# A change to a kernel

A Trainium2 kernel in raw Bass. Each change is traced through the code before it is run; then its result is given, and at the end why.

## The inputs

The reference program's inputs, by name, type and shape:

~~~text
x: float32 [8, 256, 256]
cond_1024: float32 [8, 256]
ctx_1024: float32 [8, 77, 256]
mask_BxS2_bf1: bool [8, 77]
mask_SxS_bk0: bool [256, 256]
L0_xcond_adaLN_W: float32 [256, 2304]
L0_xcond_adaLN_b: float32 [2304]
L0_xcond_norm1_w: float32 [256]
L0_xcond_qkv_W: float32 [256, 768]
L0_xcond_attn_out_W: float32 [256, 256]
L0_xcond_normc_w: float32 [256]
L0_xcond_cq_W: float32 [256, 256]
L0_xcond_ck_W: float32 [256, 256]
L0_xcond_cv_W: float32 [256, 256]
L0_xcond_co_W: float32 [256, 256]
L0_xcond_norm2_w: float32 [256]
L0_xcond_mlp_W1: float32 [256, 1024]
L0_xcond_mlp_b1: float32 [1024]
L0_xcond_mlp_W2: float32 [1024, 256]
L0_xcond_mlp_b2: float32 [256]
L1_xcond_w_ada: float32 [256, 2304]
L1_xcond_b_ada: float32 [2304]
L1_xcond_w_qkv: float32 [256, 768]
L1_xcond_b_qkv: float32 [768]
L1_xcond_w_so: float32 [256, 256]
L1_xcond_b_so: float32 [256]
L1_xcond_w_q: float32 [256, 256]
L1_xcond_b_q: float32 [256]
L1_xcond_w_kv: float32 [256, 512]
L1_xcond_b_kv: float32 [512]
L1_xcond_w_co: float32 [256, 256]
L1_xcond_b_co: float32 [256]
L1_xcond_w_m1: float32 [256, 2048]
L1_xcond_b_m1: float32 [2048]
L1_xcond_w_m2: float32 [1024, 256]
L1_xcond_b_m2: float32 [256]
L2_xcond_W_mod: float32 [256, 1536]
L2_xcond_b_mod: float32 [1536]
L2_xcond_W_qkv: float32 [256, 768]
L2_xcond_b_qkv: float32 [768]
L2_xcond_W_proj: float32 [256, 256]
L2_xcond_b_proj: float32 [256]
L2_xcond_W_qc: float32 [256, 256]
L2_xcond_b_qc: float32 [256]
L2_xcond_W_kvc: float32 [256, 512]
L2_xcond_b_kvc: float32 [512]
L2_xcond_W_cproj: float32 [256, 256]
L2_xcond_b_cproj: float32 [256]
L2_xcond_W_mlp1: float32 [256, 1024]
L2_xcond_b_mlp1: float32 [1024]
L2_xcond_W_mlp2: float32 [1024, 256]
L2_xcond_b_mlp2: float32 [256]
L3_xcond_ln_gamma: float32 [256]
L3_xcond_ln_beta: float32 [256]
L3_xcond_Wq: float32 [256, 256]
L3_xcond_Wk: float32 [256, 256]
L3_xcond_Wv: float32 [256, 256]
L3_xcond_router_W: float32 [768, 3]
L3_xcond_router_b: float32 [3]
L3_xcond_e_w1: float32 [3, 768, 512]
L3_xcond_e_b1: float32 [3, 512]
L3_xcond_e_w2: float32 [3, 512, 256]
L3_xcond_e_b2: float32 [3, 256]
L3_xcond_gate_w1: float32 [768, 256]
L3_xcond_gate_b1: float32 [256]
L3_xcond_gate_w2: float32 [256, 256]
L3_xcond_gate_b2: float32 [256]
L3_xcond_out_w: float32 [256, 256]
L3_xcond_out_b: float32 [256]
~~~

## The kernel

This version passes the check below. Parts that the changes do not touch are left out, as marked.

~~~python
from contextlib import ExitStack
import concourse.bass as bass
from concourse import mybir
ALU = mybir.AluOpType
ACT = mybir.ActivationFunctionType
F32 = mybir.dt.float32
U8 = mybir.dt.uint8
I32 = mybir.dt.int32
AX_X = mybir.AxisListType.X
P = 128
B, S, D = 8, 256, 256
SC = 77
SCP = 96
H, HD = 16, 16
CT = D // P
QT = S // P
HPT = P // HD
PAIR = 2
TURNS = B // PAIR
HID = 4 * D
HT_N = HID // P
E_N, RH = 3, 512
M3 = E_N * RH // P + CT
NEG = -3.4028234663852886e38
TAKEN = -3.0e38
SCALE = HD ** -0.5
SCALE3 = D ** -0.5
EPS = (1e-5, 1e-6, 1e-6, 1e-5)
SHIFT = 64
W_EVEN, W_ODD = 8192, 12288
SELF = {0: (2, 2), 1: (4, 1), 2: (2, 2)}
CROSS = (4, 1)
def groups(hg):
    return QT * H // hg
class Mark:
    def __init__(self, sem, per):
        self.sem, self.per, self.credit = sem, per, max(per)
    def base(self, l):
        return self.credit + TURNS * sum(self.per[:l])
    def of(self, l, i, k):
        return i * self.per[l] + (self.base(l) + k)
    def before(self, l, i, k):
        return i * self.per[l] + (self.base(l) - self.per[l] + k)
TURN_LAG = 2
SUM_LAG = 4
SPREAD_AT, VALUES_AT, OUT_AT = 2, SUM_LAG - 1, SUM_LAG
TURN_AT = (((8, 6), (6, 6), (8, 6)), (10, 9, 10))
RES_LAG, STAT_LAG, NORM_LAG = 0, 0, 1
def ends(l):
    a, c = NSELF[l] // 2, NCROSS // 2
    return [a, 2 * a, 2 * a + c, 2 * a + 2 * c]
def between(l):
    e = ends(l)
    at = {x + SPREAD_AT: [("DC" if k > 1 else "DS", k % 2)] for k, x in enumerate(e)}
    for j in range(PAIR):
        for d, name in ((VALUES_AT, "VC"), (OUT_AT, "O"), (TURN_AT[0][l][j], "T1"), (TURN_AT[0][l][j] + 1, "QC")):
            at.setdefault(e[j] + d, []).append((name, j))
    for d, name in ((OUT_AT, "OC"), (TURN_AT[1][l], "T2")):
        at.setdefault(e[2] + d, []).append((name, 0))
    return at
def tail(l):
    m = [f"M{x}" for x in range(HT_N if l == 1 else HT_N // 2)]
    first = [(x, 0) for x in m]
    if l == 1:
        first[5:5] = [("T2", 1)]
    else:
        first[4:4] = [("T2", 1)]
    first[1:1] = [("OC", 1)]
    return first + [("MO", 0)] + [(x, 1) for x in m] + [("MO", 1)]
def projection_uses(l):
    both = lambda *names: [(n, j, o) for j in range(PAIR) for n, o in names]
    if l < 3:
        uses = both(("T0", "A"))
        uses += both(("K", "A" if l == 0 else "V"), ("Q", "A"), ("V0", "V"))
        owner = {"DS": "A", "DC": "A", "VC": "A", "O": "V", "T1": "A", "QC": "A", "OC": "V", "T2": "A", "MO": "V"}
        rest = [x for step in sorted(between(l)) for x in between(l)[step]] + tail(l)
        uses += [(n, j, owner.get(n, "V" if l == 1 else "A")) for n, j in rest]
    else:
        uses = both(("T0", "A"), ("VC", "A"))
        uses += both(("Q", "A")) + both(("S", "A")) + both(("PT", "A"))
        uses += both(("EV", "A")) + both(("RL", "A")) + both(("RT", "V"))
        uses += both(*[(f"M{m}", "A") for m in range(M3 // 2)])
        uses += both(*[(f"E{e}", "V") for e in range(E_N)])
        uses += both(("GO", "V")) + both(("RR", "A")) + both(("OUT", "V"))
    return uses
NSELF = [PAIR * groups(SELF[l][0]) for l in range(3)]
NCROSS = PAIR * groups(CROSS[0])
NG = [n + NCROSS for n in NSELF] + [0]
USES = [projection_uses(l) for l in range(4)]
INDEX = [{(n, j): k for k, (n, j, _) in enumerate(u)} for u in USES]
ORDER = [[sum(x[2] == u[k][2] for x in u[:k + 1]) for k in range(len(u))] for u in USES]
COUNT = {o: [sum(x[2] == o for x in u) for u in USES] for o in "AV"}
NLN = (3, 3, 3, 1)
def by_vector(l, n):
    return n % 2 == 1 and not (l == 1 and n >= NSELF[l])
VECTORS = [("L0_xcond_norm1_w", 2), ("L0_xcond_normc_w", 2), ("L0_xcond_norm2_w", 2), ("L0_xcond_mlp_b1", 8),
           ("L1_xcond_b_qkv", 6), ("L1_xcond_b_q", 2), ("L1_xcond_b_kv", 4), ("L1_xcond_b_m1", 16),
           ("L2_xcond_b_qkv", 6), ("L2_xcond_b_qc", 2), ("L2_xcond_b_kvc", 4), ("L2_xcond_b_mlp1", 8),
           ("L3_xcond_ln_gamma", 2), ("L3_xcond_ln_beta", 2), ("L3_xcond_e_b1", 12), ("L3_xcond_gate_b1", 2)]
ROW, NROW = {}, 0
# ... lines 101 to 103 left out
NPRE = [(9 * D + 511) // 512, (9 * D + 511) // 512, (6 * D + 511) // 512]
ROWS_IN = [sum(NPRE[:l + 1]) for l in range(3)]
PRE_MODS = 1 + ROWS_IN[2] + 3
PRE_RAW = PRE_MODS + 3
PRE_ALL = PRE_RAW + 3
KEY_BANKS = CT * ((B * SC + 511) // 512)
KEYS_IN = [PRE_ALL - ROWS_IN[2] + (l + 1) * KEY_BANKS for l in range(4)]
PRE_LOADS = 2 + len(VECTORS) + 3 + 6
FIRST = 8
DVE_LINKS = (170, 296, 36, 32)
def mod_rows(KM, l):
    n = (0, 9 * D, 18 * D, 24 * D)
    return KM[0:B].rearrange("p j c h s -> p (j c h s)")[:, n[l]:n[l + 1]]
def padded(VP, j, t, n):
    return VP[0:n, j, t].rearrange("p h e (u d) -> p h (e u) d", d=HD)[:, :, 0:4:3, :]
def V3(VP, j):
    return VP[0:SCP, j, 0].rearrange("p h e w -> p (h e w)")[:, 0:D]
LINKS = {}
PRE_DVE_VAR = 2 * B + 1
PRE_DVE_CTX = PRE_DVE_VAR + 4 + B
def build(nc, a, out):
    A = lambda l, n: a[f"L{l}_xcond_{n}"]
    with ExitStack() as ctx:
        def sb(name, shape, dt=F32):
            return ctx.enter_context(nc.sbuf_tensor(name, shape, dt))
        def sem(name):
            return ctx.enter_context(nc.semaphore(name))
        X = sb("X", [P, B, QT, D])
        w_even = sb("w_even", [P, W_EVEN])
        w_odd = sb("w_odd", [P, W_ODD])
        KM = sb("KM", [P, PAIR, CT, HPT, S])
# ... lines 135 to 138 left out
        hT = sb("hT", [P, PAIR, CT, S])
        qT = sb("qT", [P, PAIR, CT, S])
        kT = sb("kT", [P, PAIR, CT, S])
        VP = sb("VP", [P, PAIR, QT, HPT, 2, 32])
# ... lines 143 to 146 left out
        kcT = sb("kcT", [P, CT, B * SC])
        cs = sb("cs", [P, PAIR, CT, SCP])
        mods = sb("mods", [P, 3, 12, B])
        cols = sb("cols", [P, PAIR, 12])
# ... lines 151 to 189 left out
        scratch = nc.dram_tensor("gate_rows", [3, B, 3 * D], F32, kind="Internal").ap()
        bank = [ctx.enter_context(nc.psum_tensor(f"bank{n}", [P, 512], F32)) for n in range(8)]
        pj, ps, pt, po = bank[0:2], bank[2:5], bank[5:7], bank[7]
        s_in = sem("inputs_landed")
        s_ada = [sem(f"ada_landed{l}") for l in range(3)]
# ... lines 195 to 210 left out
        credited = []
        def mark(name, per):
            m = Mark(sem(name), tuple(per))
            credited.append(m)
            return m
        full = mark("projection_bank_full", [len(u) for u in USES])
        emptied = {"A": mark("bank_emptied_by_scalar", COUNT["A"]), "V": mark("bank_emptied_by_vector", COUNT["V"])}
# ... lines 218 to 220 left out
        rope_ready = mark("rope_done", [4, 0, 0, 0])
        scored = mark("scores_ready", NG)
        maxed = mark("max_ready", NG)
        exped = mark("exp_ready", NG)
# ... lines 225 to 238 left out
        def region(buf, at, *shape):
            n = 1
            for s in shape:
                n *= s
            v = buf[:, at:at + n]
            if len(shape) == 2:
                v = v.rearrange("p (k n) -> p k n", n=shape[1])
            elif len(shape) == 3:
                v = v.rearrange("p (e k n) -> p e k n", k=shape[1], n=shape[2])
            return v
        def lay(buf, items):
            got, at = {}, 0
            for name, *shape in items:
                n = 1
                for s in shape:
                    n *= s
                got[name] = region(buf, at, *shape)
                at += n
            assert at <= buf.shape[1], (at, buf.shape)
            return got
        common = lambda kv, m1: [("qkv", CT, 3 * D), ("so", CT, D), ("cq", CT, D), *kv, ("co", CT, D), ("m1", CT, m1), ("m2", HT_N, D)]
        W = [lay(w_even, common([("ck", CT, D), ("cv", CT, D)], HID)),
# ... lines 261 to 264 left out
        ADA_N = (9 * D, 9 * D, 6 * D)
        WA = lay(w_odd, [("0", CT, ADA_N[0]), ("1", CT, ADA_N[1]), ("2", CT, ADA_N[2])])
# ... lines 267 to 269 left out
        LOADS = [
            [("qkv", "qkv_W"), ("so", "attn_out_W"), ("cq", "cq_W"), ("ck", "ck_W"), ("cv", "cv_W"), ("co", "co_W"), ("m1", "mlp_W1"), ("m2", "mlp_W2")],
            [("qkv", "w_qkv"), ("so", "w_so"), ("cq", "w_q"), ("ckv", "w_kv"), ("co", "w_co"), ("m1", "w_m1"), ("m2", "w_m2")],
            [("qkv", "W_qkv"), ("so", "W_proj"), ("cq", "W_qc"), ("ckv", "W_kvc"), ("co", "W_cproj"), ("m1", "W_mlp1"), ("m2", "W_mlp2")],
        ]
        LOADED = [16 * len(x) for x in LOADS] + [16 * 11]
        BROWS = [["mlp_b2"], ["b_so", "b_co", "b_m2"], ["b_proj", "b_cproj", "b_mlp2"], ["e_b2", "gate_b2", "out_b"]]
        BROW_AT = [{2: 0}, {0: 0, 1: 1, 2: 2}, {0: 0, 1: 1, 2: 2}]
        BROW_N = [16 * len(x) for x in BROWS]
        VC = lambda l, name: ROW[f"L{l}_xcond_{name}"]
        BK = {1: VC(1, "b_qkv") + 2, 2: VC(2, "b_qkv") + 2}
        BV = {(1, 0): VC(1, "b_qkv") + 4, (2, 0): VC(2, "b_qkv") + 4, (1, 1): VC(1, "b_kv") + 2, (2, 1): VC(2, "b_kvc") + 2}
        BKC = {1: VC(1, "b_kv"), 2: VC(2, "b_kvc")}
        B1 = {0: VC(0, "mlp_b1"), 1: VC(1, "b_m1"), 2: VC(2, "b_mlp1")}
        MOD = {0: [(0, 1, 2), (3, 4, 5), (6, 7, 8)], 1: [(0, 1, 2), (3, 4, 5), (6, 7, 8)], 2: [(0, 1, 2), None, (3, 4, 5)]}
        def wait_full(eng, l, i, name, j):
            eng.wait_ge(full.sem, full.of(l, i, INDEX[l][name, j] + 1))
        def wait_taken(eng, l, i, name, j):
            k = INDEX[l][name, j]
            m = emptied[USES[l][k][2]]
            eng.wait_ge(m.sem, m.of(l, i, ORDER[l][k]))
        def wait_free(eng, l, i, name, j, *needs):
            k = INDEX[l][name, j]
            last = k - 2 if k >= 2 else max(x for x in range(len(USES[l])) if x % 2 == k % 2)
            owner = USES[l][last][2]
            least = {owner: ORDER[l][last] - (0 if k >= 2 else emptied[owner].per[l])}
            for n in needs:
                x = INDEX[l][n, j]
                owner = USES[l][x][2]
                least[owner] = max(ORDER[l][x], least.get(owner, ORDER[l][x]))
            for owner, k_ in least.items():
                eng.wait_ge(emptied[owner].sem, emptied[owner].of(l, i, k_))
            return pj[k % 2]
        def bank_of(l, name, j):
            return pj[INDEX[l][name, j] % 2]
        def wait_group(eng, m, l, i, n, start=0):
            if n >= start:
                eng.wait_ge(m.sem, m.of(l, i, n - start + 1))
            else:
                eng.wait_ge(m.sem, m.before(l, i, m.per[l] + n - start + 1))
        def wait_copied(eng, l, i, n):
            g = n % NG[l]
            m = copied[by_vector(l, g)]
            k = sum(by_vector(l, x) == by_vector(l, g) for x in range(g + 1))
            eng.wait_ge(m.sem, m.of(l, i, k) if n >= 0 else m.before(l, i, k))
        def hold(eng):
            eng.sem_inc(s_held[eng is vector_engine[0]], 1)
        def parts(l, n):
            cross = n >= NSELF[l]
            hg, kts = CROSS if cross else SELF[l]
            g, per = n - NSELF[l] * cross, H // hg
            return cross, g // (QT * per), g // per % QT, g % per * hg, hg, kts, SCP if cross else kts * P, SCP if cross else P
        def layer_done(eng, l):
            eng.drain().then_inc(s_phase, 1)
            eng.wait_ge(s_phase, 5 * (l + 1))
        def hidden(j, l):
            if l == 3:
                return KM[:, j].rearrange("p c h s -> p (c h) s")
            buf = probs if j == 0 else probsT
            return buf[:, :, :].rearrange("p a (b s) -> p (a b) s", s=S)
        block = ctx.enter_context(nc.Block())
        @block.sync
        def _(sp):
            sp.dma_start(crow, a["cond_1024"]).then_inc(s_in, 16)
            ctx_tok = stage[0:SC, 0:B * D].rearrange("p (b d) -> p b d", b=B)
            sp.dma_start(ctx_tok, a["ctx_1024"].rearrange("b s d -> s b d")).then_inc(s_in, 16)
            vst = hT[:, 0, 0, 0:P]
            for n, k in VECTORS:
                r = ROW[n]
                v = a[n]
                if len(v.shape) == 2:
                    v = v.rearrange("e n -> (e n)")
                sp.dma_start(vst[r:r + k, :], v.rearrange("(k p) -> k p", p=P)).then_inc(s_in, 16)
            for l, n in enumerate(("adaLN_b", "b_ada", "b_mod")):
                sp.dma_start(mod_rows(KM, l), A(l, n).rearrange("(o n) -> o n", o=1).to_broadcast([B, ADA_N[l]])).then_inc(s_in, 16)
            for l, n in enumerate(("adaLN_W", "w_ada", "W_mod")):
                sp.dma_start(WA[str(l)], kp(A(l, n))).then_inc(s_ada[l], 16)
                if l == 0:
                    sp.dma_start(X[:, :, :, :].rearrange("p b t d -> p (b t) d"), a["x"].rearrange("b (t p) d -> p (b t) d", p=P)).then_inc(s_in, 16)
                    sp.dma_start(maskSw[:, :].rearrange("p (t k) -> p t k", t=QT), a["mask_SxS_bk0"].rearrange("(t p k) -> p t k", p=P, t=QT)).then_inc(s_in, 16)
                    sp.dma_start(maskCw[:, :], a["mask_BxS2_bf1"].rearrange("(o k) -> o k", o=1).to_broadcast([P, B * SC // 4])).then_inc(s_in, 16)
                    sp.dma_start(cosT[:, :], a["rope_cos"]).then_inc(s_in, 16)
                    sp.dma_start(sinT[:, :], a["rope_sin"]).then_inc(s_in, 16)
                    sp.dma_start(rb[:, :], A(3, "router_b").rearrange("(e o) -> e o", o=1)).then_inc(s_in, 16)
            for name, src in LOADS[0]:
                sp.dma_start(W[0][name], kp(A(0, src))).then_inc(s_w[0], 16)
            for l in range(3):
                sp.wait_ge(s_rows, ROWS_IN[l])
                for n, m in enumerate(MOD[l]):
                    g = (m or MOD[l][0])[2]
                    sp.dma_start(scratch[l, :, n * D:(n + 1) * D], mod_rows(KM, l)[:, g * D:(g + 1) * D]).then_inc(s_gates_out, 16)
            sp.wait_ge(s_gates_out, 16 * 9)
            sp.drain().then_inc(s_phase, 1)
            sp.wait_ge(s_phase, 5)
            for l in range(4):
                r = 0
                for n in BROWS[l]:
                    v = A(l, n)
                    if n == "e_b2":
                        sp.dma_start(brow[:, 0:E_N, :], v.rearrange("(o e) n -> o e n", o=1).to_broadcast([P, E_N, D])).then_inc(s_brow, 16)
                        r += E_N
                    else:
# ... lines 372 to 397 left out
                else:
                    sp.wait_ge(s_pre_empty, KEYS_IN[l])
                    with sp.Fori(0, TURNS) as i:
# ... lines 401 to 404 left out
                        for j in range(PAIR):
                            if l == 0:
                                sp.wait_ge(rope_ready.sem, rope_ready.of(l, i, 2 * j + 1))
                            else:
                                wait_taken(sp, l, i, "K", j)
                            for h in range(HPT):
                                sp.dma_start(KM[HD * h:HD * (h + 1), j, :, h, :], kT[HD * h:HD * (h + 1), j, :, :]).then_inc(keys_in[j].sem, 16)
                        for j in range(PAIR):
                            wait_group(sp, scored, l, i, (j + 1) * NSELF[l] // 2 - 1)
                            for h in range(HPT):
                                sp.dma_start(KM[HD * h:HD * (h + 1), j, :, h, 0:SC],
                                             kcT[HD * h:HD * (h + 1), :, bass.ds((i * PAIR + j) * SC, SC)]).then_inc(keys_in[j].sem, 16)
                if l < 3:
                    layer_done(sp, l + 1)
        @block.gpsimd
        def _(pool):
# ... lines 421 to 436 left out
            for j in range(PAIR):
                nc.gpsimd.memset(KM[:, j].rearrange("p c h s -> p (c h s)"), 0.0).then_inc(s_const, 1)
            pool.drain().then_inc(s_phase, 1)
            pool.wait_ge(s_phase, 5)
            def inverse(l, i, k):
                pool.wait_ge(var_ready.sem, var_ready.of(l, i, k + 1))
                nc.gpsimd.tensor_tensor(rstd[:, k % 2, :], ve[:, k % 2, :], mhalf[:, 0:QT], ALU.pow).then_inc(rstd_ready.sem, 1)
# ... lines 444 to 459 left out
            def turn(l, i, more):
                for j in range(PAIR):
                    pick(l, i, j)
                for k in range(2, 2 * NLN[l]):
                    inverse(l, i, k)
                if more:
                    for k in range(PAIR):
                        inverse(l, i + 1, k)
            for l in range(4):
# ... lines 469 to 473 left out
                with pool.Fori(0, TURNS - 1) as i:
                    turn(l, i, True)
                turn(l, TURNS - 1, False)
                if l < 3:
                    layer_done(pool, l + 1)
        @block.tensor
        def _(pe):
            uses = [0]
            def pre_bank():
                u = uses[0]
                uses[0] += 1
                if 1 <= u - 2 <= ROWS_IN[2]:
                    pe.wait_ge(s_rows, u - 2)
                elif u >= 2:
                    pe.wait_ge(s_pre_empty, max(1, u - 1 - ROWS_IN[2]))
                return pj[u % 2]
            def mm(dst, pairs):
                for n, (x, y) in enumerate(pairs):
                    last = nc.tensor.matmul(dst, x, y, start=(n == 0), stop=(n == len(pairs) - 1))
                return last
            pe.wait_ge(s_in, 16 * PRE_LOADS)
            pe.wait_ge(s_const, 2)
            b_ = pre_bank()
            for c in range(CT):
                nc.tensor.transpose(b_[:, c * B:(c + 1) * B], crow[:, c * P:(c + 1) * P], ident[0:B, 0:B])
            pe.wait_ge(s_pre_act, 1)
            for c in range(CT):
                nc.tensor.transpose(b_[:, (2 + c) * B:(3 + c) * B], srow[:, c * P:(c + 1) * P], ident[0:B, 0:B])
            nc.tensor.transpose(b_[:, P:P + NROW], hT[0:NROW, 0, 0, 0:P], ident[0:NROW, 0:NROW]).then_inc(s_pre_full, 1)
            pe.wait_ge(s_pre_empty, 1)
            for l in range(3):
# ... lines 505 to 510 left out
            for l in range(3):
                pe.wait_ge(s_rows, ROWS_IN[l])
                b_ = pre_bank()
                rows = mod_rows(KM, l)
                at = 0
                for m in MOD[l]:
                    if m is None:
                        continue
                    for chunk in m[0:2]:
                        for c in range(CT):
                            last = nc.tensor.transpose(b_[:, at:at + B], rows[:, chunk * D + c * P:chunk * D + (c + 1) * P], ident[0:B, 0:B])
                            at += B
                last.then_inc(s_pre_full, 1)
            for norm in range(2):
# ... lines 525 to 527 left out
                for b0 in range(0, B, 3):
                    b_ = pre_bank()
                    for b in range(b0, min(b0 + 3, B)):
                        for c in range(CT):
                            at = (c * 3 + b - b0) * SC
                            last = nc.tensor.transpose(b_[:, at:at + SC], ctx_tok[:, b, c * P:(c + 1) * P], ident[0:SC, 0:SC])
                    last.then_inc(s_pre_full, 1)
            pe.drain().then_inc(s_phase, 1)
            pe.wait_ge(s_phase, 5)
            def context_keys(l):
                src = ctxnT if l == 2 else ctxT
                for c in range(CT):
                    for n in range(0, B * SC, 512):
                        w = min(512, B * SC - n)
                        b_ = pre_bank()
                        mm(b_[:, 0:w], [(W[l]["ck"][:, k, c * P:(c + 1) * P], src[:, k, n:n + w]) for k in range(CT)]).then_inc(s_pre_full, 1)
            def to_channels(l, i, j, n):
                pe.wait_ge(xh_ready.sem, xh_ready.of(l, i, 2 * n + j + 1))
                b_ = wait_free(pe, l, i, f"T{n}", j)
                for t in range(QT):
                    for c in range(CT):
                        last = nc.tensor.transpose(b_[:, c * S + t * P:c * S + (t + 1) * P], xh[:, j, t, c * P:(c + 1) * P], ident[:, :])
                last.then_inc(full.sem, 1)
            def channels_out(l, i, name, j, w, at, rhs, *needs, ks=CT):
                b_ = wait_free(pe, l, i, name, j, *needs)
                for c in range(2):
                    last = mm(b_[:, c * S:(c + 1) * S], [(w[:, k, at + c * P:at + (c + 1) * P], rhs(k)) for k in range(ks)])
                last.then_inc(full.sem, 1)
            def tokens_out(l, i, name, j, w, at, lhs, *needs, ks=CT, late=None):
                b_ = wait_free(pe, l, i, name, j, *needs)
                for t in range(QT):
                    for k in range(ks):
                        if late and t == 0 and k == ks - 2:
                            wait_taken(pe, l, i, late, j)
                        last = nc.tensor.matmul(b_[:, t * D:(t + 1) * D], lhs(k)[:, t * P:(t + 1) * P], w[:, k, at:at + D], start=(k == 0), stop=(k == ks - 1))
                last.then_inc(full.sem, 1)
            def use(l, i, name, j):
                w = W[l]
                x = lambda k: hT[:, j, k, :]
                o = lambda k: oT[:, j, k, :]
                if name in ("DS", "DC"):
                    pe.wait_ge(spread.sem, spread.of(l, i, 2 * (name == "DC") + j + 1))
                    b_ = wait_free(pe, l, i, name, j)
                    for t in range(QT):
                        for c in range(CT):
                            last = nc.tensor.transpose(b_[:, c * S + t * P:c * S + (t + 1) * P], rden[:, t * D + c * P:t * D + (c + 1) * P], ident[:, :])
                    last.then_inc(full.sem, 1)
                elif name == "VC":
                    pe.wait_ge(picked.sem, picked.of(l, i, j + 1))
                    b_ = wait_free(pe, l, i, "VC", j)
                    mm(b_[0:SCP, 0:D], [(cs[:, j, k, :], w["cv"][:, k, :]) for k in range(CT)]).then_inc(full.sem, 1)
                elif name in ("O", "OC"):
                    cross = name == "OC"
                    pe.wait_ge(normed.sem, normed.of(l, i, 2 * cross + j + 1))
                    tokens_out(l, i, name, j, w["co" if cross else "so"], 0, o)
                elif name in ("T1", "T2"):
                    to_channels(l, i, j, int(name[1]))
                elif name == "QC":
                    channels_out(l, i, "QC", j, w["cq"], 0, x, "T1")
                elif name == "MO":
                    hid = hidden(j, l)
                    last = HT_N - 1 if l == 1 else HT_N // 2 - 1
                    tokens_out(l, i, "MO", j, w["m2"], 0, lambda k: hid[:, k, :], f"M{last - (2 if l == 1 else 1)}", ks=HT_N, late=f"M{last}")
                elif l == 1:
                    m = int(name[1:])
                    b_ = wait_free(pe, l, i, name, j, "T2")
                    for half in range(2):
                        at = half * HID + m * P
                        last = mm(b_[:, half * S:(half + 1) * S], [(w["m1"][:, k, at:at + P], x(k)) for k in range(CT)])
                    last.then_inc(full.sem, 1)
                else:
                    channels_out(l, i, name, j, w["m1"], 2 * int(name[1:]) * P, x, "T2")
            def attentions(l, i):
                e = ends(l)
                for step in range(NG[l] + SUM_LAG):
                    if step < NG[l]:
                        n = step
                        cross, j, qt, h0, hg, kts, width, kp_ = parts(l, n)
                        if n in (0, *e):
                            if l == 0 and not cross:
                                pe.wait_ge(rope_ready.sem, rope_ready.of(l, i, 2 * j + 2))
                            else:
                                wait_taken(pe, l, i, "QC" if cross else "Q", j)
                            pe.wait_ge(keys_in[j].sem, keys_in[j].of(l, i, 256 if cross else 128))
                        wait_group(pe, exped, l, i, n - 3 if n >= 3 else -1)
                        for x in range(hg):
                            h = h0 + x
                            keys = KM[:, j, h // HPT, h % HPT, 0:SCP] if cross else (
                                KM[:, j, h // HPT, h % HPT, qt * P:(qt + 1) * P] if kts == 1 else KM[:, j, h // HPT, h % HPT, :])
                            last = nc.tensor.matmul(ps[n % 3][:, x * width:(x + 1) * width], qT[:, j, h // HPT, qt * P:(qt + 1) * P], keys, start=True, stop=True)
                        last.then_inc(scored.sem, 1)
                    if 0 <= step - TURN_LAG < NG[l]:
                        n = step - TURN_LAG
                        cross, j, qt, h0, hg, kts, width, kp_ = parts(l, n)
                        if l == 1 and cross:
                            pe.wait_ge(chosen.sem, chosen.of(l, i, n - NSELF[l] + 1))
                        else:
                            wait_group(pe, exped, l, i, n)
                        wait_copied(pe, l, i, n - 2)
                        for x in range(hg):
                            for k in range(kts):
                                at = (x * kts + k) * P
                                keys_ = SC if cross else P
                                last = nc.tensor.transpose(pt[n % 2][0:keys_, at:at + P], probs[:, n % 4, x * width + k * P:x * width + k * P + keys_], ident[:, :])
                        last.then_inc(turned.sem, 1)
                    if 0 <= step - SUM_LAG < NG[l]:
                        n = step - SUM_LAG
                        cross, j, qt, h0, hg, kts, width, kp_ = parts(l, n)
                        if n in (0, *e):
                            k = 2 * cross + j
                            if k:
                                pe.wait_ge(normed.sem, normed.of(l, i, k))
                            else:
                                pe.wait_ge(normed.sem, normed.before(l, i, 4))
                            wait_taken(pe, l, i, "VC" if cross else "V0", j)
                        wait_copied(pe, l, i, n)
                        for x in range(0, hg, 2):
                            h = h0 + x
                            quad, c = h % HPT // 2, h // HPT
                            at = slice(c * S + qt * P, c * S + (qt + 1) * P)
                            for u in range(2):
                                for k in range(kts):
                                    kt = qt if (kts == 1 and not cross) else k
                                    col = ((x + u) * kts + k) * P
                                    last = nc.tensor.matmul(po[32 * quad:32 * quad + 32, at], VP[0:kp_, j, kt, h // 2, u, :], probsT[0:kp_, n % 4, col:col + P],
                                                            start=(u == 0 and k == 0), stop=(u == 1 and k == kts - 1))
                        last.then_inc(summed.sem, 1)
                    for name, j in between(l).get(step, ()):
                        use(l, i, name, j)
            for l in range(3):
                w = W[l]
                pe.wait_ge(s_w[l], LOADED[l])
                context_keys(l)
                pe.wait_ge(s_pre_empty, KEYS_IN[l])
                with pe.Fori(0, TURNS) as i:
                    for j in range(PAIR):
                        to_channels(l, i, j, 0)
                    for j in range(PAIR):
                        x = lambda k: hT[:, j, k, :]
                        channels_out(l, i, "K", j, w["qkv"], D, x, "T0")
                        channels_out(l, i, "Q", j, w["qkv"], 0, x)
# ... lines 669 to 678 left out
            for m in range(M3):
                for k in range(CT):
                    lhs = W3["e1a"][:, m // 4, k, m % 4 * P:(m % 4 + 1) * P] if m < 4 * E_N else W3["g1a"][:, k, (m - 4 * E_N) * P:(m - 4 * E_N + 1) * P]
                    last = nc.tensor.matmul(b_[:, m * B:(m + 1) * B], lhs, cT[:, k, :], start=(k == 0), stop=(k == CT - 1))
            mm(b_[0:E_N, M3 * B:(M3 + 1) * B], [(W3["ra"][:, k, :], cT[:, k, :]) for k in range(CT)]).then_inc(s_pre_full, 1)
            pe.wait_ge(s_pre_empty, KEYS_IN[3] + 1)
            with pe.Fori(0, TURNS) as i:
                for j in range(PAIR):
                    to_channels(l, i, j, 0)
                    pe.wait_ge(picked.sem, picked.of(l, i, j + 1))
                    b_ = wait_free(pe, l, i, "VC", j)
                    mm(b_[0:SCP, 0:D], [(cs[:, j, k, :], w["cv"][:, k, :]) for k in range(CT)]).then_inc(full.sem, 1)
                for j in range(PAIR):
                    channels_out(l, i, "Q", j, w["wq"], 0, lambda k: hT[:, j, k, :], "T0")
                for j in range(PAIR):
                    b_ = wait_free(pe, l, i, "S", j, "Q")
                    for t in range(QT):
                        last = mm(b_[:, t * SC:(t + 1) * SC], [(qT[:, j, k, t * P:(t + 1) * P], kT[:, j, k, 0:SC]) for k in range(CT)])
                    last.then_inc(full.sem, 1)
                for j in range(PAIR):
                    pe.wait_ge(dve3.sem, dve3.of(l, i, 3 + j))
                    b_ = wait_free(pe, l, i, "PT", j)
                    for t in range(QT):
                        last = nc.tensor.transpose(b_[0:SC, t * P:(t + 1) * P], probs[:, j, t * SC:(t + 1) * SC], ident[:, :])
                    last.then_inc(full.sem, 1)
                for j in range(PAIR):
                    b_ = wait_free(pe, l, i, "EV", j, "PT", "VC")
                    for c in range(CT):
                        last = nc.tensor.matmul(b_[:, c * S:(c + 1) * S], V3(VP, j)[:, c * P:(c + 1) * P], probsT[0:SCP, j, 0:S], start=True, stop=True)
                    last.then_inc(full.sem, 1)
                comb = lambda j: (lambda k: hT[:, j, k, :] if k < CT else qT[:, j, k - CT, :])
                for j in range(PAIR):
                    b_ = wait_free(pe, l, i, "RL", j, "EV")
                    mm(b_[0:E_N, 0:S], [(W3["r"][:, k, :], comb(j)(k)) for k in range(4)]).then_inc(full.sem, 1)
                for j in range(PAIR):
                    b_ = wait_free(pe, l, i, "RT", j, "RL")
                    hold(pe)
                    for t in range(QT):
                        last = nc.tensor.transpose(b_[:, t * E_N:(t + 1) * E_N], logT[:, j, t * P:(t + 1) * P], ident[0:E_N, 0:E_N])
                    last.then_inc(full.sem, 1)
                for j in range(PAIR):
# ... lines 720 to 729 left out
                for j in range(PAIR):
                    b_ = wait_free(pe, l, i, "RR", j, f"E{E_N - 1}")
                    for t in range(QT):
                        for c in range(CT):
                            last = nc.tensor.transpose(b_[:, c * S + t * P:c * S + (t + 1) * P], xh[:, j, t, c * P:(c + 1) * P], ident[:, :])
                    last.then_inc(full.sem, 1)
                for j in range(PAIR):
                    tokens_out(l, i, "OUT", j, W3["out"], 0, lambda k: hT[:, j, k, :], "RR")
        @block.scalar
        def _(act):
            uses = [0]
            def pre_bank():
                u = uses[0]
                uses[0] += 1
                act.wait_ge(s_pre_full, u + 1)
                return pj[u % 2]
            ident_ = lambda o, x, **kw: nc.scalar.activation(o, x, ACT.Identity, **kw)
            copy_ = lambda o, x: nc.scalar.activation(o, x, ACT.Copy)
# ... lines 748 to 784 left out
            def context_keys(l):
                for c in range(CT):
                    for n in range(0, B * SC, 512):
                        w = min(512, B * SC - n)
                        b_ = pre_bank()
                        o = kcT[:, c, n:n + w]
                        if l in BKC:
                            last = ident_(o, b_[:, 0:w], bias=vec[:, BKC[l] + c:BKC[l] + c + 1])
                        else:
                            last = copy_(o, b_[:, 0:w])
                        last.then_inc(s_pre_empty, 1)
            def channels(l, i, j, n):
                wait_full(act, l, i, f"T{n}", j)
                b_ = bank_of(l, f"T{n}", j)
                for c in range(CT):
                    if l == 3:
                        sc, bi = vec[:, VC(3, "ln_gamma") + c:][:, 0:1], vec[:, VC(3, "ln_beta") + c:][:, 0:1]
                    else:
                        sc, bi = cols[:, j, 4 * n + 2 + c:4 * n + 3 + c], cols[:, j, 4 * n + c:4 * n + c + 1]
                    if l == 2 and n == 1:
                        last = copy_(hT[:, j, c, :], b_[:, c * S:(c + 1) * S])
                    elif l == 1 and n == 0:
                        ident_(hT[:, j, c, 0:S - SHIFT], b_[:, c * S + SHIFT:(c + 1) * S], bias=bi, scale=sc)
                        last = ident_(hT[:, j, c, S - SHIFT:S], b_[:, c * S:c * S + SHIFT], bias=bi, scale=sc)
# ... lines 809 to 811 left out
            def queries(l, i, j, cross):
                name = "QC" if cross else "Q"
                wait_full(act, l, i, name, j)
                b_ = bank_of(l, name, j)
                scale = SCALE3 if l == 3 else SCALE
                if l in (1, 2):
                    for c in range(CT):
                        bias = bq[:, l - 1, 2 * cross + c:2 * cross + c + 1]
                        last = ident_(qT[:, j, c, :], b_[:, c * S:(c + 1) * S], bias=bias, scale=scale)
                else:
                    last = nc.scalar.activation(qT[:, j].rearrange("p c s -> p (c s)"), b_[:, :], ACT.Copy, scale=scale)
                last.then_inc(emptied["A"].sem, 1)
            def use(l, i, name, j):
# ... lines 825 to 831 left out
                elif name == "QC":
                    queries(l, i, j, 1)
                elif name[0] == "M" and name != "MO":
                    hid, m = hidden(j, l), int(name[1:])
                    wait_full(act, l, i, name, j)
# ... lines 837 to 844 left out
            def attentions(l, i):
                for step in range(NG[l] + SUM_LAG):
                    if 0 <= step - TURN_LAG < NG[l] and not by_vector(l, step - TURN_LAG):
                        n = step - TURN_LAG
                        kp_ = parts(l, n)[-1]
# ... lines 850 to 852 left out
                    if step < NG[l]:
                        n = step
                        cross, j, qt, h0, hg, kts, width, kp_ = parts(l, n)
                        wait_group(act, maxed, l, i, n)
                        wait_group(act, turned, l, i, n - 4)
                        keys_ = SC if cross else width
                        for x in range(hg):
                            acc = {} if l == 1 and cross else {"accum_out": sums[:, j, qt, h0 + x:h0 + x + 1]}
                            last = nc.scalar.activation(probs[:, n % 4, x * width:x * width + keys_], ps[n % 3][:, x * width:x * width + keys_],
                                                        ACT.Exp, bias=nmax[:, n % 4, x:x + 1], **acc)
                        last.then_inc(exped.sem, 1)
                    for name, j in between(l).get(step, ()):
                        use(l, i, name, j)
            def values(l, i, j):
                wait_full(act, l, i, "VC", j)
                b_ = bank_of(l, "VC", j)
                if l == 3:
                    last = copy_(V3(VP, j), b_[0:SCP, 0:D])
                else:
                    last = copy_(padded(VP, j, 0, SCP), b_[0:SCP, 0:D].rearrange("p (h e d) -> p h e d", e=2, d=HD))
                last.then_inc(emptied["A"].sem, 1)
            for l in range(3):
# ... lines 875 to 895 left out
            with act.Fori(0, TURNS) as i:
# ... lines 897 to 908 left out
                for j in range(PAIR):
                    wait_full(act, l, i, "PT", j)
                    copy_(probsT[0:SCP, j, 0:S], bank_of(l, "PT", j)[0:SCP, 0:S]).then_inc(emptied["A"].sem, 1)
                for j in range(PAIR):
                    wait_full(act, l, i, "EV", j)
                    copy_(qT[:, j].rearrange("p c s -> p (c s)"), bank_of(l, "EV", j)[:, :]).then_inc(emptied["A"].sem, 1)
                for j in range(PAIR):
                    act.wait_ge(picked.sem, picked.of(l, i, j + 1))
# ... lines 917 to 940 left out
        def _(dve):
# ... lines 942 to 944 left out
            def link(ins):
                links[0] += 1
                ins.then_inc(dve_own.sem, 1)
            def settle():
                l, i = where
                dve.wait_ge(dve_own.sem, dve_own.of(l, i, links[0]))
            uses = [1]
            pre = [0]
            def pre_link(ins, wait=True):
                pre[0] += 1
                ins.then_inc(s_pre_dve, 1)
                if wait:
                    dve.wait_ge(s_pre_dve, pre[0])
# ... lines 958 to 970 left out
            for l in range(3):
                for n in range(0, ADA_N[l], 512):
# ... lines 973 to 975 left out
                    uses[0] += 1
                    r = mod_rows(KM, l)[:, n:n + w]
                    nc.vector.tensor_tensor(r, b_[0:B, 0:w], r, ALU.add).then_inc(s_rows, 1)
            dve.wait_ge(s_pre_full, PRE_RAW)
# ... lines 980 to 985 left out
            def statistics(l, i, j, n):
                b = i * PAIR + j
                hold(dve)
                for t in range(QT):
                    link(nc.vector.bn_stats(stats[:, j, t, :], X[:, bass.ds(b, 1), t, :].rearrange("p o d -> p (o d)")))
                settle()
                hold(dve)
                for t in range(QT):
                    link(nc.vector.bn_aggr(mv[:, j, t, :], stats[:, j, t, :]))
                settle()
                nc.vector.tensor_scalar(ve[:, j, :], mv[:, j, :, 1], EPS[l], None, ALU.add).then_inc(var_ready.sem, 1)
            def normalise(l, i, j, n):
                b = i * PAIR + j
                dve.wait_ge(rstd_ready.sem, rstd_ready.of(l, i, 2 * n + j + 1))
                for t in range(QT):
                    last = nc.vector.tensor_scalar(xh[:, j, t, :], X[:, bass.ds(b, 1), t, :].rearrange("p o d -> p (o d)"),
                                                   mv[:, j, t, 0:1], rstd[:, j, t:t + 1], ALU.subtract, ALU.mult)
                last.then_inc(xh_ready.sem, 1)
            def residual(l, i, j, n, name):
# ... lines 1005 to 1007 left out
                u = kT[:, j].rearrange("p c s -> p (c s)").rearrange("p (t d) -> p t d", t=QT)
                gate = not (l == 2 and n == 1)
                x = X[:, bass.ds(b, 1)].rearrange("p o t d -> p (o t) d")
                row = BROW_AT[l].get(n)
                g = gates[:, j, n, :].unsqueeze(1).to_broadcast([P, QT, D])
                if n == 0:
                    dve.wait_ge(gates_in[j].sem, gates_in[j].of(l, i, 16))
                if row is not None:
                    bb = brow[:, row, :].unsqueeze(1).to_broadcast([P, QT, D])
                    nc.vector.tensor_tensor(u, b_, bb, ALU.add).then_inc(emptied["V"].sem, 1)
# ... lines 1018 to 1026 left out
            def rope(l, i, j, name):
                wait_taken(dve, l, i, name, j)
                hold(dve)
                x = name == "Q"
                r = (qT if x else kT)[:, j].rearrange("p c s -> p (c s)")
                swap = stage[:, (2 * j + x) * 512:(2 * j + x + 1) * 512]
                n = 512 // P
# ... lines 1034 to 1040 left out
                nc.vector.tensor_tensor(r, r, swap, ALU.add).then_inc(rope_ready.sem, 1)
            def keys(l, i, j):
                wait_full(dve, l, i, "K", j)
                b_ = bank_of(l, "K", j)
                for c in range(CT):
                    last = nc.vector.tensor_scalar(kT[:, j, c, :], b_[:, c * S:(c + 1) * S], vec[:, BK[l] + c:BK[l] + c + 1], None, ALU.add)
                last.then_inc(emptied["V"].sem, 1)
            def values(l, i, j):
                wait_full(dve, l, i, "V0", j)
                b_ = bank_of(l, "V0", j)
                for t in range(QT):
                    last = nc.vector.tensor_copy(padded(VP, j, t, P), b_[:, t * D:(t + 1) * D].rearrange("p (h e d) -> p h e d", e=2, d=HD))
                last.then_inc(emptied["V"].sem, 1)
            def spread_sums(l, i, j, cross):
                wait_group(dve, exped, l, i, ends(l)[2 * cross + j] - 1)
                if l == 1 and cross:
                    dve.wait_ge(chosen.sem, chosen.of(l, i, ends(l)[2 + j] - NSELF[l]))
                link(nc.vector.reciprocal(rsum[:, :, :], sums[:, j, :, :]))
                settle()
                o = rden[:, :].rearrange("p (t h d) -> p t h d", t=QT, h=H)
                nc.vector.tensor_copy(o, rsum[:, :, :].unsqueeze(3).to_broadcast([P, QT, H, HD])).then_inc(spread.sem, 1)
            def heads_out(l, i, j, cross):
# ... lines 1063 to 1065 left out
                wait_taken(dve, l, i, "DC" if cross else "DS", j)
                if l == 1 and not cross:
                    ov = o.rearrange("p (c s) -> p c s", c=CT)
                    pv = po[:, :].rearrange("p (c s) -> p c s", c=CT)
# ... lines 1070 to 1074 left out
                if bias is None:
                    last.then_inc(normed.sem, 1)
                    return
                link(last)
                settle()
# ... lines 1080 to 1082 left out
            def maxima(l, i, n):
                cross, j, qt, h0, hg, kts, width, kp_ = parts(l, n)
                wait_group(dve, scored, l, i, n)
                wait_group(dve, exped, l, i, n - 4)
                keys_ = SC if cross else width
                sc = ps[n % 3][:, 0:hg * width].rearrange("p (h k) -> p h k", h=hg)[:, :, 0:keys_]
                if l == 0:
                    hold(dve)
                    for x in range(hg):
                        m = maskCj[:, j, :] if cross else maskS[:, qt, :]
                        link(nc.vector.tensor_tensor_reduce(sc[:, x, :], sc[:, x, :], m, 1.0, NEG, ALU.add, ALU.max, top1[:, n % 4, x:x + 1]))
                    settle()
                    nc.vector.tensor_scalar(nmax[:, n % 4, 0:hg], top1[:, n % 4, 0:hg], -1.0, None, ALU.mult).then_inc(maxed.sem, 1)
                elif l == 1 and cross:
                    hold(dve)
                    for x in range(hg):
                        link(nc.vector.max(top1[:, x, :], sc[:, x, :]))
                    settle()
                    hold(dve)
                    for x in range(hg):
                        link(nc.vector.match_replace(left1[:, x, :], top1[:, x, :], sc[:, x, :], TAKEN))
                    nc.vector.tensor_scalar(nmax[:, n % 4, 0:hg], top1[:, :, 0], -1.0, None, ALU.mult).then_inc(maxed.sem, 1)
                    settle()
                    hold(dve)
                    for x in range(hg):
                        link(nc.vector.max(top2[:, x, :], left1[:, x, :]))
                    settle()
                    hold(dve)
                    for x in range(hg):
                        link(nc.vector.match_replace(left2[:, n % 2, x, :], top2[:, x, :], left1[:, x, :], TAKEN))
                else:
                    nc.vector.tensor_reduce(nmax[:, n % 4, 0:hg], sc, AX_X, ALU.max, negate=True).then_inc(maxed.sem, 1)
            def strike(l, i, n):
                cross, j, qt, h0, hg, kts, width, kp_ = parts(l, n)
                wait_group(dve, exped, l, i, n)
                settle()
                p = probs[:, n % 4, 0:hg * width].rearrange("p (h k) -> p h k", h=hg)[:, :, 0:SC]
                for x in range(hg):
                    last = nc.vector.scalar_tensor_tensor(p[:, x, :], left2[:, n % 2, x, :], TAKEN, p[:, x, :], ALU.is_equal, ALU.mult,
                                                          accum_out=sums[:, j, qt, h0 + x:h0 + x + 1])
                last.then_inc(chosen.sem, 1)
            def attentions(l, i):
                e = ends(l)
                for step in range(NG[l] + SUM_LAG + 1):
# ... lines 1127 to 1129 left out
                    if step < NG[l]:
                        maxima(l, i, step)
                    if l == 1 and NSELF[l] <= step - 1 < NG[l]:
                        strike(l, i, step - 1)
                    if 0 <= step - TURN_LAG < NG[l] and by_vector(l, step - TURN_LAG):
                        n = step - TURN_LAG
                        kp_ = parts(l, n)[-1]
# ... lines 1137 to 1150 left out
            def turn(l, i, more):
                    links[0] = FIRST
                    where[:] = [l, i]
                    for j in range(PAIR):
                        if l > 0:
                            keys(l, i, j)
                        else:
                            rope(l, i, j, "K")
# ... lines 1159 to 1163 left out
                    for name, j in tail(l):
# ... lines 1165 to 1168 left out
                        elif name == "MO":
                            if l == 0 and j == 0:
                                dve.wait_ge(s_brow, BROW_N[0])
                            residual(l, i, j, 2, "MO")
                            if j == 0 and more:
                                for x in range(PAIR):
                                    statistics(l, i + 1, x, 0)
                                wait_taken(dve, l, i, "T2", PAIR - 1)
                                for x in range(PAIR):
                                    normalise(l, i + 1, x, 0)
                        elif l == 1 and name[0] == "M":
                            hid, m = hidden(j, l), int(name[1:])
                            dve.wait_ge(silu_done.sem, silu_done.of(l, i, j * HT_N + m + 1))
# ... lines 1182 to 1184 left out
            def first_norm(l):
                links[0] = 0
                where[:] = [l, 0]
                for j in range(PAIR):
                    statistics(l, 0, j, 0)
                for j in range(PAIR):
                    normalise(l, 0, j, 0)
                assert links[0] == FIRST, links[0]
            for l in range(3):
                first_norm(l)
                with dve.Fori(0, TURNS - 1) as i:
                    turn(l, i, True)
                    LINKS[l] = links[0] - FIRST
                turn(l, TURNS - 1, False)
# ... lines 1199 to 1204 left out
            def last_layer(l, i, more):
                links[0] = FIRST
                where[:] = [l, i]
                for j in range(PAIR):
                    wait_full(dve, l, i, "S", j)
                    sc = bank_of(l, "S", j)[:, 0:QT * SC].rearrange("p (t k) -> p t k", t=QT)
                    nc.vector.tensor_reduce(nmax[:, j, 0:QT], sc, AX_X, ALU.max, negate=True).then_inc(dve3.sem, 1)
                for j in range(PAIR):
                    wait_taken(dve, l, i, "S", j)
# ... lines 1214 to 1274 left out
            with dve.Fori(0, TURNS - 1) as i:
                last_layer(3, i, True)
                LINKS[3] = links[0] - FIRST
            last_layer(3, TURNS - 1, False)
        assert tuple(LINKS[l] for l in range(4)) == DVE_LINKS, LINKS
def kernel(**inputs):
# ... lines 1281 to 1292 left out
    arrays["rope_cos"] = np.ascontiguousarray(np.tile(np.cos(emb).astype(np.float32).T, (HPT, 1)))
    arrays["rope_sin"] = np.ascontiguousarray(np.tile((np.sin(emb).astype(np.float32) * sign).T, (HPT, 1)))
    aps = {n: nc.dram_tensor(f"in_{n}", x.shape, mybir.dt.from_np(x.dtype), kind="ExternalInput").ap() for n, x in arrays.items()}
    out = nc.dram_tensor("out", (B, S, D), F32, kind="ExternalOutput").ap()
    build(nc, aps, out)
    r = run(nc, [{f"in_{n}": x for n, x in arrays.items()}], core_ids=[0])
    return r.results[0]["out"]
~~~

## The check

Each version is built for the chip and then run in the instruction-level simulator with its race detector on. The run must end, and the outputs must be finite and agree with the reference within bounds. A version can fail by a data race, a semaphore race, a deadlock, NaN or inf, wrong values, a read of memory that it has not written, or a refusal by the build. The simulator fills memory that was never written with NaN and refuses most reads of bytes that still belong to an earlier tile.

## Change 1, to the kernel above

~~~diff
--- before.py
+++ after.py
@@ -44,7 +44,7 @@
 TURN_LAG = 2
 SUM_LAG = 4
 SPREAD_AT, VALUES_AT, OUT_AT = 2, SUM_LAG - 1, SUM_LAG
-TURN_AT = (((8, 6), (6, 6), (8, 6)), (10, 9, 10))
+TURN_AT = (((8, 7), (6, 6), (8, 7)), (10, 9, 10))
 RES_LAG, STAT_LAG, NORM_LAG = 0, 0, 1
 def ends(l):
     a, c = NSELF[l] // 2, NCROSS // 2
~~~

### Trace

1. The diff has one hunk. `TURN_AT[0]` goes from `((8, 6), (6, 6), (8, 6))` to `((8, 7), (6, 6), (8, 7))`. For layers 0 and 2 and pair member j = 1, `between(l)` therefore places `("T1", 1)` one step later, and `("QC", 1)` (at `TURN_AT[0][l][j] + 1`) one step later too. The projection banks `pj`, the semaphores `full` and `emptied`, and the buffers `hT` and `qT` are touched through those uses. No shape changes.

2. Numbers for layer 0. `SELF[0] = (2, 2)` gives `groups(2)` = 2·16/2 = 16, so `NSELF[0]` = 32. `CROSS = (4, 1)` gives 8 per member, so `NCROSS` = 16 and `NG[0]` = 48. `ends(0)` = [16, 32, 40, 48]. Layer 2 has the same numbers.

3. The table `between(0)` by hand: 18 DS0; 19 VC0; 20 O0; 24 T1,0; 25 QC0; 34 DS1; 35 VC1; 36 O1. Then T1,1 moves from 32+6 = 38 to 32+7 = 39, and QC1 moves from 39 to 40. After them come 42 DC0, 44 OC0, and 50 with DC1 followed by T2,0.

4. Does the projection order change, so that `INDEX`, `ORDER` or bank parity shift? `projection_uses` sorts the steps. Before: O1 (36), T1,1 (38), QC1 (39), DC0 (42). After: 36, 39, 40, 42. The sequence is identical, so each use keeps its index, its bank `pj[k % 2]` and its count. The vector engine's link totals depend on which work is done, and no use is added or dropped; the printed lines give no reason for `DVE_LINKS` to disagree. This suspicion closes.

5. Who needs QC1, and at which step? In the tensor queue's `attentions`, the score part of a step opens with `if n in (0, *e):`, and for cross groups runs `wait_taken(pe, l, i, "QC" if cross else "Q", j)`. The set is {0, 16, 32, 40, 48}. At step 32, n = 32 gives cross, g = 0, j = 0: QC0 was issued at step 25, so it is fine. At step 40, n = 40 gives g = 8, per = 16/4 = 4, and j = 8 // (2·4) = 1. So step 40 waits for ("QC", 1) to be taken.

6. Where is QC1 issued within a step? The line `for name, j in between(l).get(step, ()): use(l, i, name, j)` is the last part of the step body, after the scores, the transposes and the sums. Previously QC1 was issued at the end of step 39 and the wait came at the start of step 40. Now QC1 is issued at the end of step 40, behind the wait at its start, in the same tensor instruction stream.

7. Can the wait be met some other way? The owner of QC is "A", since `owner` has no entry giving it to V in layer 0 and `"QC": "A"` is explicit. The wait is `emptied["A"]` ≥ `of(0, i, ORDER[0][k])`, and at i = 0 that is the credit plus the number of A uses up to and including QC1. The A uses before it supply one fewer. The increment that completes the count is `last.then_inc(emptied["A"].sem, 1)` in `queries`, behind `wait_full(act, l, i, name, j)`, which needs the `full` increment from `channels_out(l, i, "QC", j, ...)`. That matmul stands after the blocked wait. A later A use such as DC0 cannot help, as it too is issued later on the tensor queue.

8. Do the other engines break the loop? The scalar engine at step 40 first waits on `maxed` for group 40, the vector engine's `maxima` waits on `scored` for group 40, and the tensor queue has not issued those scores. Each engine stands still behind the tensor stream, which waits on itself.

9. Member 0, for comparison: QC0 at 25 against its wait at step 32, unaffected. Layer 1: e = [8, 16, 24, 32], T1,1 at 16+6 = 22 and QC1 at 23, against its wait at step 24, so layer 1 is untouched. Layer 2 repeats layer 0's fault but is never reached.

10. Could something fail sooner? Up to step 40, the only printed difference is T1,1 issued at 39 rather than 38, still gated by `xh_ready` and `wait_free` in `to_channels`. The vector lines that schedule the residual are left out; a shift there would still sit behind counted semaphores. Nothing printed gives a race before the stop.

11. Forecast: on every schedule the first trip of layer 0 should stop at step 40 of the tensor queue, waiting for a QC1 that the same queue has yet to issue. A deadlock ranks first.

Verdict before the run: it deadlocks (chance of passing: 2 in 100).

### Result

The version deadlocked.

~~~text
DeadlockException: Deadlock detected!
simulate(): machine quiescent with 6 timeline(s) still parked — deadlock:
  Core 0: ACT waits for PE, PE waits for ACT.
  The program has branches, so an instruction said to be still to come may never run.
  Core 0: ACT is stuck at I-5774 (EventSemaphore, just before kernel.py:747): probs_transposed (Sem134) is 86 and must be >= 87. PE I-1410 (Matmult, kernel.py:631) adds 1 on each pass of its loop, and PE is stuck in that loop at I-2150; 127 more instructions would add to it.
  Core 0: PE is stuck at I-2150 (EventSemaphore, just before kernel.py:617): bank_emptied_by_scalar (Sem124) is 43 and must be >= 44. ACT I-5387 (Activation, kernel.py:746) adds 1 on each pass of its loop, and ACT is stuck in that loop at I-5774; 95 more instructions would add to it.
  Core 0: DVE is stuck at I-7974 (EventSemaphore, just before kernel.py:1093): scores_ready (Sem130) is 88 and must be >= 89. PE I-1392 (Matmult, kernel.py:617) adds 1 on each pass of its loop, and PE is stuck in that loop at I-2150; 127 more instructions would add to it.
  Core 0: PL is stuck at I-836 (TensorTensor, kernel.py:443): variance_ready (Sem126) is 10 and must be >= 11. DVE I-7654 (TensorScalarPtr, kernel.py:996) adds 1 on each pass of its loop, and DVE is stuck in that loop at I-7974; 37 more instructions would add to it.
  ... the rest is left out
~~~

## Trying a fix

Steps 5 to 7 found it: `bank_emptied_by_scalar` needs 44, credit 30 plus `QC1`'s order 14; `scores_ready` 89 is 48 + 41, group 40. The scalar queue actually stops at `turned` 87, group 38. The message is cut. `QC1` must precede step 40 while `T1` stays at 39.

~~~diff
--- before.py
+++ after.py
@@ -54,5 +54,5 @@
     at = {x + SPREAD_AT: [("DC" if k > 1 else "DS", k % 2)] for k, x in enumerate(e)}
     for j in range(PAIR):
-        for d, name in ((VALUES_AT, "VC"), (OUT_AT, "O"), (TURN_AT[0][l][j], "T1"), (TURN_AT[0][l][j] + 1, "QC")):
+        for d, name in ((VALUES_AT, "VC"), (OUT_AT, "O"), (TURN_AT[0][l][j], "T1"), (TURN_AT[0][l][j] + 1 - (TURN_AT[0][l][j] == NCROSS // 2 - 1), "QC")):
             at.setdefault(e[j] + d, []).append((name, j))
     for d, name in ((OUT_AT, "OC"), (TURN_AT[1][l], "T2")):
~~~

In layers 0 and 2, `T1` and then `QC` of member 1 both stand at step 39, before the wait of step 40. The other offsets and the projection order stay. `QC` waits for `T1` to be taken, so `hT` is complete; the scalar queue can take `T1` within step 39 because group 39 is already scored. The remaining risk is a left-out vector line that depends on `TURN_AT`; it is small. Chance of passing: 93 in 100.

The patched version passed the check.

The run confirms that member 1's `QC` can share step 39 with `T1` in layers 0 and 2; the patched version was not run on a chip. The patch cures the fault without a new wait. It gives up the later `QC` and the step between the two uses, so `QC` waits for `T1` behind no new group's scores. Issuing the step's uses before its scores on the tensor queue alone would not mend the change: in step 40 the scalar queue comes to `QC` only after the exponentials of group 40, which need those scores.

## Why change 1 failed

An engine's queue is issued in order, so a wait cannot be met by work that depends on a later instruction of that queue; the rule comes from the code's issue order. Before the change, `QC1` at step 39 stood ahead of the wait. A chip would hang too (not run): the Trainium skill's page on debugging hangs names unsatisfiable semaphore waits as a cause.

The trace in hindsight. The forecast was right, for the right cause. Steps 5 to 7 decided it: the wait opens step 40 and QC1 closes it.

Step 8 is false in "The scalar engine at step 40 first waits on `maxed` for group 40": the branch for `step - TURN_LAG` = 38 precedes it, and 38 is even and so not `by_vector`. Its body is left out, but the order of the branches is printed, and the message shows the scalar engine parked on the transposes.

The result settles step 4's doubt about `DVE_LINKS`, since the build went through, and step 10's about an earlier race. Step 10 is also inexact in "the only printed difference": before the stop, QC1 is missing from step 39 as well, which does not change its conclusion. Step 10 rested partly on left-out vector lines; the patched version's pass shows that they also allow T1,1 at step 39.

To carry over. When a schedule table moves an issue by a step, compare its new step with the step where the same engine waits for its result, and check whether the issue stands before or after that wait inside the step body. Check also that the engine which takes the result can reach it without work that stands behind the wait.
